# A change to a kernel

A Trainium2 kernel in raw Bass. Each change is traced through the code before it is run; then its result is given, and at the end why.

## The inputs

From the reference program:

~~~python
kernel_name = 'mk_adj_preln_d4_adj_r2_2770e9'
~~~

The reference program's inputs, by name, type and shape:

~~~text
x: float32 [16, 512, 128]
adj: float32 [512, 512]
L0_gnn_alpha_train: float32 [512]
L0_gnn_w: float32 [128, 128]
L0_gnn_d: float32 [128]
L0_gnn_fc_in_w: float32 [128, 128]
L0_gnn_fc_in_b: float32 [128]
L1_gnn_W1: float32 [128, 128]
L1_gnn_b1: float32 [128]
L1_gnn_W2: float32 [128, 128]
L1_gnn_b2: float32 [128]
L2_gnn_W1: float32 [256, 128]
L2_gnn_b1: float32 [256]
L2_gnn_g1: float32 [256]
L2_gnn_be1: float32 [256]
L2_gnn_W2: float32 [128, 256]
L2_gnn_b2: float32 [128]
L2_gnn_g2: float32 [128]
L2_gnn_be2: float32 [128]
L3_gnn_Wg0: float32 [128, 128]
L3_gnn_bg0: float32 [128]
L3_gnn_Wg1: float32 [128, 128]
L3_gnn_bg1: float32 [128]
L3_gnn_Wih: float32 [4, 512, 128]
L3_gnn_Whh: float32 [4, 512, 128]
L3_gnn_bih: float32 [4, 512]
L3_gnn_bhh: float32 [4, 512]
~~~

## The kernel

This version passes the check below. Parts that the changes do not touch are left out, as marked.

~~~python
from contextlib import ExitStack, contextmanager
import numpy as np
import concourse.bass as bass
from concourse import mybir
F32 = mybir.dt.float32
U32 = mybir.dt.uint32
ALU = mybir.AluOpType
ACT = mybir.ActivationFunctionType
AX = mybir.AxisListType
ds = bass.ds
P = 128
NB = 16
N = 512
KB = N // P
D = 128
EULER = 8
# ... lines 17 to 21 left out
NEWTON = 8
# ... lines 23 to 26 left out
EPS = 1e-5
SKIPS = 4
PANEL = 16
PANELS = N // PANEL
NS = 2 * PANEL
# ... lines 32 to 38 stand in the diff
UNITS = sum(NB // nbt // 2 * p for p, nbt, _ in LSTM_PLAN)
def gate_order(k):
    return (0, 2, 3) if k == 0 else (0, 2, 1, 3)
def gates_upto(k):
    return 0 if k == 0 else 4 * k - 1
def gates_before(p):
    return sum(NB // nbt // 2 * gates_upto(q) for q, nbt, _ in LSTM_PLAN if q < p)
def parts_before(p):
    return sum(NB // nbt // 2 * 4 * (q - 1) for q, nbt, _ in LSTM_PLAN if q < p)
TILES = 8 + 4 * EULER
def tile_of(t):
    g, r = divmod(t, TILES)
    if r < 4:
        return g, None, r
    return g, EULER - (r - 4) // 4, r % 4
# ... lines 54 to 63 stand in the diff
        self.scalar[r].append(key)
        self.seen[key] = r
# ... lines 66 to 86 stand in the diff
        g, k, j = tile_of(t)
        free = [("tile", t - 4)] if t >= 4 else [last]
        if k is None:
            if j == 0:
                for h in range(8):
# ... lines 92 to 106 stand in the diff
    return {TOP: (2, 2), TOP + 1: (1, 4)}.get(lv, (KB, 1))
COLS = {}
def _pack(name, n):
    COLS[name] = (sum(c for _, c in COLS.values()), n)
for _name, _n in (("alpha", KB), ("d", 1), ("fcb", 1), ("b1", 1), ("l2b1", 2), ("l2g1", 2), ("l2be1", 2),
# ... lines 112 to 114 left out
class Chain:
    def __init__(self, eng, sem):
        self.eng, self.sem, self.n = eng, sem, 0
    def go(self, ins):
        ins.then_inc(self.sem, 1)
        self.n += 1
    def step(self, ins):
        self.go(ins)
        self.wait()
    def mark(self, ins):
        self.go(ins)
        return self.n
    def need(self, n):
        self.eng.wait_ge(self.sem, n)
# ... lines 129 to 141 left out
def build(nc, t, out):
    with ExitStack() as ctx:
        def sb(name, shape, dt=F32):
            return ctx.enter_context(nc.sbuf_tensor(name, shape, dt))
        def sem(name):
            return ctx.enter_context(nc.semaphore(name))
        X = sb("X", [P, NB, KB, D])
# ... lines 149 to 158 left out
        LT = sb("LT", [P, KB, N])
# ... lines 160 to 163 left out
        ones = sb("ones", [P, P])
# ... lines 165 to 168 left out
        G = sb("G", [P, EULER, D])
        cols = sb("cols", [P, NCOLS])
        rows = sb("rows", [P, 4, D])
        sm = sb("sm", [P, 64, 4])
        stat = sb("stat", [P, 2, NB, 6])
        lnst = sb("lnst", [P, NB * KB, 6])
# ... lines 175 to 181 stand in the diff
        step2 = sb("step2", [P, KB, 2])
# ... lines 183 to 192 stand in the diff
        WT = [sb(f"WT{u}", [P, KB, D])[:, :, :] for u in range(2)]
        rsrow = sb("rsrow", [P, N])
        bn = sb("bn", [P, 16])
        ps = ctx.enter_context(nc.psum_tensor("ps", [P, 8, 512], F32))
        Hf = H[:, :, :, :].rearrange("p b k d -> p (b k d)")
        def big(base, k):
            return base[:, k * KB * N:(k + 1) * KB * N].rearrange("p (k n) -> p k n", k=KB)
        DO, RR, TT, LE = (big(Hf, k) for k in range(4))
# ... lines 201 to 207 stand in the diff
        SI = AS[:, :, :, P:ROW]
        def blocks_of(row):
            return row.rearrange("p (c q t) -> p q c t", q=QUADS, t=QUAD)
        def four(x):
            return x.unsqueeze(2).broadcast_to([P, x.shape[1], QUADS])
# ... lines 213 to 215 left out
        drow, erow_s = DO[:, 2, :], DO[:, 3, :]
# ... lines 217 to 224 left out
        ST = x0T[:, :, :].rearrange("p q n -> p (q n)")[:, 0:9 * (D + 1)].rearrange("p (k e) -> p k e", k=9)
        DTI = x0T[:, 3, N - D:N]
        w_of = WT
        def r_row(k):
            return (urow, qrow)[k // 4][0:1, (k % 4) * D:(k % 4 + 1) * D]
        def state(k):
            return B1 if k % 2 == 0 else B0
        wcol = {k: cols[:, o:o + n] for k, (o, n) in COLS.items()}
        W = {n: wts[:, k, :] for k, n in enumerate(
            ("fcT", "wT", "W1", "W2", "l2W1a", "l2W1b", "l2W2a", "l2W2b", "Wg0", "Wg1", "fc", "M2"))}
        ident = same[:, 0, :]
# ... lines 236 to 258 left out
        S = {n: sem(n) for n in names}
# ... lines 260 to 276 left out
        table = lnst[:, :, :].rearrange("p a b -> p (a b)")
# ... lines 278 to 292 left out
        MU = [SOf[:, 48 + 4 * n:52 + 4 * n] for n in range(2)]
# ... lines 294 to 328 left out
        def _(sp):
# ... lines 330 to 337 left out
            sp.dma_start(table[:, 0:NEED], t["dc"]).then_inc(S["dc_loaded"], 16)
# ... lines 339 to 346 left out
        def _(pe):
# ... lines 348 to 352 left out
            for k in range(KB):
                m = mm(ps[:, 0, :], ones[:], adjT[:, k, :], start=(k == 0), stop=(k == KB - 1))
            m.then_inc(S["pre_row"], 1)
            for k in range(2):
                pe.wait_ge(S["pre_diag"], k + 1)
                mm(ps[:, 1 + k, :], ones[:], (qrow, urow)[k][:], start=True, stop=True).then_inc(S["pre_row2"], 1)
            pe.wait_ge(S["pre_diag"], 3)
# ... lines 360 to 370 stand in the diff
                       start=False, stop=(a > 0), skip_group_check=True)
                if a == 0:
                    m = mm(ps[:, 4, 0:D], ident, DTI, start=False, stop=True, skip_group_check=True)
                if a == (t + 1) // 3:
                    m.then_inc(S["table_ps"], 1)
            def out_part(a):
                pe.wait_ge(S["table_sb"], EULER + 1)
                if a < 2:
                    for k in range(4 * a, 4 * a + 4):
                        turn(ps[:, 4 + k // 4, (k % 4) * D:(k % 4 + 1) * D], ST[:, k, 0:D])
                else:
                    for k in range(4 * a - 8, 4 * a - 4):
                        m = mm(ps[0:1, 6 + k // 4, (k % 4) * D:(k % 4 + 1) * D], ST[:, k, D:D + 1], ident,
# ... lines 384 to 402 stand in the diff
                if part == 0:
                    if t >= 4:
                        pe.wait_ge(S["eu_sb"], t - 3)
                    else:
                        pe.wait_ge(S["w_tile_sb"], EULER + 1)
                if k is None:
                    pe.wait_ge(S["x0_ready"], 8 * g + 2 * j + 2)
                    for nb in range(2 * part, 2 * part + 2):
                        m = turn(ps[:, bank, nb * P:(nb + 1) * P], B0[:, j, nb, :])
# ... lines 412 to 450 stand in the diff
            def keep_clock(n):
                if n:
                    mm(ps[:, 7, 0:n], ident, eye[:, 0, 0:n], start=True, stop=True)
# ... lines 454 to 476 stand in the diff
            def pivot_row(r):
# ... lines 478 to 484 stand in the diff
                pe.wait_ge(S["zu_ready"], (p + 1) * PANEL - 1)
# ... lines 486 to 503 stand in the diff
                    reflect(r, r % PANEL, r // P)
                if p < PANELS - 1:
                    panel_update(p)
            pe.wait_ge(S["x_ready"], N - 1)
            pe.wait_ge(S["e_ready"], N - 1)
            pe.wait_ge(S["zu_ready"], N - 2)
            mm(ps[:, 1, QUAD:QUAD + NS - 1], spread(XYEG[:, 1], KB - 1, 2), SI[:, KB - 1, 0, 0:NS - 1],
               start=True, stop=True).then_inc(S["coef_ps"], 1)
            pe.wait_ge(S["dots_in"], N - 1)
            mm(ps[:, 3, 0:1], ones[:], dots[:, 0:1], start=True, stop=True).then_inc(S["dots_ps"], 1)
# ... lines 514 to 615 left out
            with pe.Fori(0, NB // 2) as i:
# ... lines 617 to 622 left out
                for s in range(2):
                    pe.wait_ge(S["agg_sb"], 2 * i + s + 1)
                    mm(ps[:, 4 * s + 1, :], W["W1"], AG[:, s, :], start=True, stop=True).then_inc(S["h1_ps"], 1)
# ... lines 626 to 703 left out
            for p, nbt, nw in LSTM_PLAN:
                turns = NB // nbt // 2
                M = nbt * nw
# ... lines 707 to 735 left out
        def _(pool):
# ... lines 737 to 745 left out
            g_ = nc.gpsimd
            pool.wait_ge(S["loaded"], 16 * LOADS)
            g_.memset(x0T[:, :, :], 0.0).then_inc(S["table_in"], 1)
            g_.tensor_copy(XYEG[:, 1, :, 2:3], eye[:, :, 1:2]).then_inc(S["e_ready"], 1)
            for b in range(KB):
                step(g_.memset(QT[:, b, :], 0.0))
                m = g_.tensor_copy(QT[:, b, b * P:(b + 1) * P], ident)
                if b < KB - 1:
                    go(m)
                else:
                    m.then_inc(S["qt_zero"], 1)
            g_.tensor_scalar(above, below, -1.0, None, ALU.mult).then_inc(S["above_ready"], 1)
            def reflect(r, j, k):
# ... lines 759 to 774 stand in the diff
                xb = X[:, 4 * g:4 * g + 4, i, :]
                g_.tensor_tensor(xb, xb, B1[:, :, i, :], ALU.add).then_inc(S["x_added"], 1)
            pool.wait_ge(S["above_ready"], 1)
            for p in range(PANELS):
                for r in panel_rows(p):
                    reflect(r, r % PANEL, r // P)
# ... lines 781 to 787 left out
            def merge(lv):
# ... lines 789 to 800 left out
                if lv < LEVELS - 1:
# ... lines 802 to 805 left out
                    to_rows(MMf, FR8, lv, g_.tensor_tensor).then_inc(S["fl_in"], 1)
# ... lines 807 to 821 left out
                g_.tensor_tensor(cn["sk"], a, cn["kept"], ALU.mult).then_inc(S["sign_out"], 1)
                for it in range(NEWTON):
                    mu, mu2 = MU[it % 2], MU[(it + 1) % 2]
                    pool.wait_ge(S["mu_ready"], NEWTON * lv + it + 1)
                    if it == 0:
                        scaled(K8[:, 0:4], cn["right"], 2e-5, ALU.mult, 1.0 - 1e-5, ALU.add)
                        scaled(K8[:, 4:8], cn["right"], 2e-5, ALU.mult, -1.0 - 1e-5, ALU.add)
                        g_.tensor_tensor(grid(LEf, lv), grid(LEf, lv), col_grid(cn["gap4"], lv), ALU.mult).then_inc(S["le_ready"], 1)
# ... lines 830 to 834 left out
                    g_.tensor_tensor(Q6[:, 3, :], Q6[:, 4, :], Q6[:, 5, :], ALU.mult).then_inc(S["pq_ready"], 1)
# ... lines 836 to 840 left out
                    g_.tensor_scalar(mu2, mu2, 0.5, None, ALU.mult).then_inc(S["br_ready"], 1)
# ... lines 842 to 844 left out
                to_rows(MMf, cn["gone"], lv, g_.tensor_tensor).then_inc(S["idg_ready"], 1)
# ... lines 846 to 862 left out
        def _(act):
            fn = nc.scalar.activation
            def ln_root(k):
                act.wait_ge(S["ln_in"], 2 * k + 1)
                fn(lnc[:, 1, :], lnc[:, 0, :], ACT.Sqrt).then_inc(S["ln_root"], 1)
            def ln(k):
                ln_root(k)
                act.wait_ge(S["ln_in"], 2 * k + 2)
                for b in range(NB):
                    for nb in range(KB):
                        c = b * KB + nb
                        m = fn(H[:, b, nb, :], X[:, b, nb, :], ACT.Relu, bias=lnc[:, 3, c:c + 1],
                               scale=lnc[:, 2, c:c + 1])
# ... lines 876 to 879 left out
            fn(sm[:, 2:4, :], sm[:, 0:2, :], ACT.Sqrt).then_inc(S["pre_sqrt_out"], 1)
            def table_fill():
# ... lines 882 to 884 left out
                fn(ST[:, 0, D:D + 1], wcol["fcb"], ACT.Copy).then_inc(S["table_sb"], 1)
            def table_evict(t):
                act.wait_ge(S["table_ps"], t + 1)
                for a in range((t + 1) // 3 + 1):
                    k0, k1 = 3 * a, min(3 * a + 3, t + 2)
                    m = fn(ST[:, k0:k1, :].rearrange("p k e -> p (k e)"), ps[:, 4 + a, 0:(k1 - k0) * (D + 1)], ACT.Copy)
                m.then_inc(S["table_sb"], 1)
            def table_out():
                act.wait_ge(S["table_ps"], EULER + 1)
                fn(G[:, :, :].rearrange("p k e -> p (k e)"), ps[:, 4:6, :].rearrange("p a e -> p (a e)"), ACT.Copy)
                fn(urow[0:1, :], ps[0:1, 6, :], ACT.Copy)
                fn(qrow[0:1, :], ps[0:1, 7, :], ACT.Copy).then_inc(S["table_sb"], 1)
            table_fill()
            ln_root(0)
            def w_evict(u):
                act.wait_ge(S["w_tile_ps"], u + 1)
                fn(w_of[u % 2], ps[:, 4 + u % 2, :].rearrange("p (k d) -> p k d", k=KB), ACT.Copy).then_inc(S["w_tile_sb"], 1)
            def euler_input(i):
# ... lines 903 to 905 left out
                for nb in range(2 * h, 2 * h + 2):
                    c = (4 * g + q) * KB + nb
                    m = fn(B0[:, q, nb, :], X[:, 4 * g + q, nb, :], ACT.Relu, bias=lnc[:, 3, c:c + 1],
                           scale=lnc[:, 2, c:c + 1])
                m.then_inc(S["x0_ready"], 1)
            def euler_evict(t):
                g, k, j = tile_of(t)
                act.wait_ge(S["eu_ps"], t + 1)
                if k is None:
                    fn(x0T[:, j, :], ps[:, 4 + t % 4, :], ACT.Copy).then_inc(S["eu_sb"], 1)
                    return
                if k == EULER and j == 0 and g > 0:
                    act.wait_ge(S["x_added"], KB * g)
                fn(state(k)[:, :, j, :], ps[:, 4 + t % 4, :].rearrange("p (b d) -> p b d", b=4), ACT.Copy)\
# ... lines 920 to 926 stand in the diff
                    elif kind == "out":
                        table_out()
                    elif kind == "w":
                        w_evict(i)
                    elif kind == "input":
# ... lines 932 to 943 stand in the diff
                for r in panel_rows(p):
                    reflect(r, r % PANEL, r // P)
                if p < PANELS - 1:
                    k = (p + 1) * PANEL // P
                    act.wait_ge(S["sit_ps"], p + 1)
                    fn(SIT[:, k * P:N], ps[0:NS, 2, k * P:N], ACT.Copy).then_inc(S["sit_sb"], 1)
            def vectors_turned(lv):
                n = (1, 2, 4)[max(lv - TOP + 1, 0)]
                act.wait_ge(S["vt_ps"], lv + 1)
                if lv < TOP:
                    fn(MM[:, 3, :], ps[:, 2, :], ACT.Copy).then_inc(S["vt_sb"], 1)
                elif lv == TOP:
                    fn(MM[:, 2:4, :], ps[:, 2:4, :], ACT.Copy).then_inc(S["vt_sb"], 1)
                else:
                    fn(MM[:, :, :], ps[:, 0:4, :], ACT.Copy).then_inc(S["vt_sb"], 1)
            def vectors_update(lv):
                act.wait_ge(S["qn_ps"], lv + 1)
                if lv < TOP:
                    blocks16 = flat(QT[:, :, :]).rearrange("p (b n) -> p b n", n=P)[:, 0:16:5, :]
                    fn(blocks16, ps[:, 3, :].rearrange("p (b n) -> p b n", n=P), ACT.Copy).then_inc(S["qn_sb"], 1)
# ... lines 964 to 967 left out
            def merge(lv):
# ... lines 969 to 976 left out
                for it in range(NEWTON):
# ... lines 978 to 980 left out
                    fn(small("root"), small("disc"), ACT.Sqrt).then_inc(S["sqrt_ready"], 1)
                act.wait_ge(S["disc_ready"], lv * (NEWTON + 1) + NEWTON + 1)
                fn(small("root"), small("disc"), ACT.Sqrt).then_inc(S["sqrt_ready"], 1)
            act.wait_ge(S["tables_ready"], 1)
            fn(roots[:, :, 4:8], roots[:, :, 0:4], ACT.Sqrt).then_inc(S["tables_ready"], 1)
# ... lines 986 to 989 left out
            fn(U[:, :, :], ps[:, 0:4, :], ACT.Copy).then_inc(S["z_ready"], 1)
            act.wait_ge(S["x_added"], 4 * KB)
            with act.Fori(0, LOCAL) as l:
                act.wait_ge(S["y_ps"], l + 1)
                fn(XT_[:, 0:2, :], ps[:, 5:7, :], ACT.Copy).then_inc(S["y_sb"], 1)
            for n in range(KB):
                act.wait_ge(S["vtr_ps"], n + 1)
                fn(VTs, ps[:, 7, :], ACT.Copy).then_inc(S["vtr_sb"], 1)
                act.wait_ge(S["wy_ps"], n + 1)
                fn(urow[:], ps[:, 4, :], ACT.Copy).then_inc(S["wy_sb"], 1)
                act.wait_ge(S["w_ps"], n + 1)
                fn(qrow[:], ps[:, 5, :], ACT.Copy).then_inc(S["w_sb"], 1)
            act.wait_ge(S["ut_ps"], 1)
            fn(UT[:, :, :], ps[:, 0:4, :], ACT.Copy).then_inc(S["ut_sb"], 1)
            ln(1)
            with act.Fori(0, NB // 2) as i:
                for s in range(2):
                    act.wait_ge(S["agg_ps"], i * 2 + s + 1)
                    fn(AG[:, s, :], ps[:, 4 * s, :], ACT.Copy).then_inc(S["agg_sb"], 1)
# ... lines 1009 to 1018 left out
            fn(bn[:, 4:6], bn[:, 2:4], ACT.Sqrt).then_inc(S["bn1_root"], 1)
            act.wait_ge(S["bn1_in"], 2)
            with act.Fori(0, NB // 2) as i:
                for s in range(2):
                    act.wait_ge(S["d_y_ps"], i * 2 + s + 1)
                    for h in range(2):
                        fn(RL[:, 2 * s + h, :], ps[:, 4 * s + h, :], ACT.Relu, bias=bn[:, 8 + h:9 + h],
                           scale=bn[:, 6 + h:7 + h]).then_inc(S["d_r_sb"], 1)
            act.wait_ge(S["bn2_in"], 1)
            fn(bn[:, 2:3], bn[:, 1:2], ACT.Sqrt).then_inc(S["bn2_root"], 1)
            act.wait_ge(S["bn2_in"], 2)
            with act.Fori(0, NB // 2) as i:
                for s in range(2):
                    fn(RL[:, s, :], H[:, ds(i * 2 + s, 1), :, :].rearrange("p o k d -> p (o k d)"), ACT.Identity,
                       bias=bn[:, 5:6], scale=bn[:, 4:5]).then_inc(S["e_sb"], 1)
                act.wait_ge(S["e_ps"], i * 2 + 2)
            ln(3)
            with act.Fori(0, NB // 2) as i:
                for s in range(2):
                    act.wait_ge(S["g_agg_ps"], i * 2 + s + 1)
                    fn(RL[:, s, :], ps[:, 4 * s, :], ACT.Copy).then_inc(S["g_agg_sb"], 1)
# ... lines 1040 to 1042 left out
                for s in range(2):
                    act.wait_ge(S["g_agg2_ps"], i * 2 + s + 1)
                    fn(RL[:, 2 + s, :], ps[:, 4 * s + 2, :], ACT.Copy).then_inc(S["g_agg2_sb"], 1)
# ... lines 1046 to 1051 left out
            for p, nbt, nw in LSTM_PLAN:
                turns, M = NB // nbt // 2, nbt * nw
# ... lines 1054 to 1068 left out
        def _(dve):
# ... lines 1070 to 1072 left out
            tt, ts_, stt = v.tensor_tensor, v.tensor_scalar, v.scalar_tensor_tensor
            def ttr(out, a, b, acc, scale=1.0, init=0.0):
                return v.tensor_tensor_reduce(out=out, in0=a, in1=b, scale=scale, scalar=init, op0=ALU.mult,
                                              op1=ALU.add, accum_out=acc)
            def ln(k):
# ... lines 1078 to 1083 left out
                ts_(lnc[:, 0, :], lnmv[:, :, 1], EPS, None, ALU.add).then_inc(S["ln_in"], 1)
                dve.wait_ge(S["ln_root"], k + 1)
                inv_root(lnc[:, 2, :], lnc[:, 0, :], lnc[:, 1, :], lnc[:, 3, :])
                stt(lnc[:, 3, :], lnmv[:, :, 0], -1.0, lnc[:, 2, :], ALU.mult, ALU.mult).then_inc(S["ln_in"], 1)
# ... lines 1088 to 1093 left out
            v.memset(ones[:], 1.0).then_inc(S["ones_ready"], 1)
# ... lines 1095 to 1143 left out
            ts_(urow[:, 0:D], W["wT"], xcol[:, 0:1], None, ALU.mult).then_inc(S["m2_in"], 1)
            dve.wait_ge(S["m2_ps"], 1)
            step(ts_(W["M2"], ident, 1.0 - DT, None, ALU.mult))
            step(stt(W["M2"], ps[:, 4, 0:D], DT, W["M2"], ALU.mult, ALU.add))
            dve.wait_ge(S["pre_row"], 1)
            v.tensor_copy(rsrow[:], ps[:, 0, :]).then_inc(S["lt_ready"], 1)
            tt(lbias[:], wcol["bih"], wcol["bhh"], ALU.add).then_inc(S["lstm_bias"], 1)
            ln(0)
            go(v.memset(V[:], 0.0))
            go(v.memset(ES[:, :, 0], 0.0))
# ... lines 1154 to 1164 stand in the diff
                return tile[:, k:KB, c:c + 1].rearrange("p b o -> p (b o)")
# ... lines 1166 to 1179 stand in the diff
                    if r > 1:
# ... lines 1181 to 1238 stand in the diff
                        go(m)
                    else:
                        m.then_inc(S["g_ready"], 1)
            def a_block(b, k):
                return AS[:, b, :, k * QUAD:P].rearrange("p q (c t) -> p q c t", t=QUAD)
            def panel_update(p):
                k = (p + 1) * PANEL // P
                dve.wait_ge(S["sit_ps"], p + 1)
                dve.wait_ge(S["saved"], (p + 1) * PANEL - 1)
# ... lines 1248 to 1250 left out
                done = sum(KB - (q + 1) * PANEL // P for q in range(p))
                for b in range(k, KB):
                    dve.wait_ge(S["panel_ps"], done + b - k + 1)
                    m = tt(a_block(b, k), a_block(b, k), blocks_of(ps[:, b, k * P:N]), ALU.add)
                    if b == KB - 1:
                        m.then_inc(S["x_ready"], 1)
                    else:
# ... lines 1258 to 1270 stand in the diff
            step(tt(XYEG[:, 1, KB - 1, 3:4], a_column(KB - 1, N - 1), tsc[:, 10:11], ALU.add))
            tt(dots[:, 0:1], XYEG[:, 1, KB - 1, 3:4], XYEG[:, 1, KB - 1, 2:3], ALU.mult).then_inc(S["dots_in"], 1)
            dve.wait_ge(S["saved"], N - 2)
            go(ts_(ES[:, N - 2, 0:1], ps[:, 1, QUAD + NS - 2:QUAD + NS - 1], -1.0, None, ALU.mult))
            dve.wait_ge(S["dots_ps"], N - 1)
            go(v.tensor_copy(drow[:, N - 1:N], ps[:, 3, 0:1]))
            aerow = RR[:, 0, :]
# ... lines 1278 to 1283 stand in the diff
            step(tt(drow, drow, aerow, ALU.subtract))
            v.tensor_reduce(small("t2"), TT[:, 0, :].rearrange("p (b n) -> p b n", b=KB), AX.X, ALU.add).then_inc(S["es_in"], 1)
            step(tt(drow[:, 1:N], drow[:, 1:N], aerow[:, 0:N - 1], ALU.subtract))
            step(tt(TT[:, 1, :].rearrange("p (b n) -> p b n", b=KB), drow.rearrange("p (b n) -> p b n", b=KB),
                    ident.unsqueeze(1).broadcast_to([P, KB, P]), ALU.mult))
            step(v.tensor_reduce(small("D"), TT[:, 1, :].rearrange("p (b n) -> p b n", b=KB), AX.X, ALU.add))
            dve.wait_ge(S["dc_loaded"], 16)
            to_rows(DGf, small("D"), 0, tt).then_inc(S["rhs_ready"], 1)
# ... lines 1292 to 1315 left out
            def merge(lv):
# ... lines 1317 to 1325 left out
                def pair(x):
# ... lines 1327 to 1331 left out
                D_, Ds, gap, o = cn["D"], cn["Ds"], gaps[:, 4 * lv:4 * lv + 4], cn["Ds"]
# ... lines 1333 to 1409 left out
                tt(grid(DOf, lv), poles, col_grid(o, lv), ALU.subtract).then_inc(S["mu_ready"], 1)
# ... lines 1411 to 1416 left out
                for it in range(NEWTON):
                    mu, mu2 = MU[it % 2], MU[(it + 1) % 2]
# ... lines 1419 to 1444 left out
                    tt(QF[:, 1:3, :], QF[:, 1:3, :], pair(UU), ALU.subtract).then_inc(S["a_ready"], 1)
# ... lines 1446 to 1450 left out
                    ts_(cn["disc"], cn["disc"], 1e-34, None, ALU.max).then_inc(S["disc_ready"], 1)
# ... lines 1452 to 1470 left out
                mu = MU[NEWTON % 2]
# ... lines 1472 to 1488 left out
                ts_(cn["disc"], cn["disc"], 1e-34, None, ALU.max).then_inc(S["disc_ready"], 1)
# ... lines 1490 to 1498 left out
                if lv < TOP:
                    own, gone = big_of(VVf, lv), MMf[:, 0:n4]
                elif lv == TOP:
                    own = VVf[:, 0:4 * w].rearrange("p (a q t) -> p a q t", a=2, t=P)[:, :, 0:4:3, :]
                    gone = MMf[:, 0:n4].rearrange("p (a r t) -> p a r t", a=2, r=2)
                else:
                    own = VVf[:, 0:4 * w].rearrange("p (q t) -> p q t", t=P)[:, 0:16:5, :]
                    gone = MMf[:, 0:n4].rearrange("p (a t) -> p a t", a=KB)
                tt(own, own, gone, ALU.add).then_inc(S["v_ready"], 1)
# ... lines 1508 to 1537 left out
            with ch.loop(LOCAL) as l:
# ... lines 1539 to 1541 left out
                mb = m.unsqueeze(1).broadcast_to([P, KB, P])
# ... lines 1543 to 1556 left out
            with dve.Fori(0, NB // 2) as i:
# ... lines 1558 to 1561 left out
                for s in range(2):
                    dve.wait_ge(S["l1_ps"], i * 2 + s + 1)
                    xb = X[:, ds(i * 2 + s, 1), :, :].rearrange("p o k d -> p (o k d)")
# ... lines 1565 to 1604 left out
            with dve.Fori(0, NB // 2) as i:
                for s in range(2):
                    dve.wait_ge(S["e_ps"], i * 2 + s + 1)
                    xb = X[:, ds(i * 2 + s, 1), :, :].rearrange("p o k d -> p (o k d)")
# ... lines 1609 to 1613 left out
            for p, nbt, nw in LSTM_PLAN:
                turns, M = NB // nbt // 2, nbt * nw
# ... lines 1616 to 1641 left out
            with dve.Fori(0, NB // 2) as i:
                for s in range(2):
                    dve.wait_ge(S["out_ps"], i * 2 + s + 1)
                    xb = X[:, ds(i * 2 + s, 1), :, :].rearrange("p o k d -> p (o k d)")
# ... lines 1646 to 1693 left out
~~~

## The check

Each version is built for the chip and then run in the instruction-level simulator with its race detector on. The run must end, and the outputs must be finite and agree with the reference within bounds. A version can fail by a data race, a semaphore race, a deadlock, NaN or inf, wrong values, a read of memory that it has not written, or a refusal by the build. The simulator fills memory that was never written with NaN and refuses most reads of bytes that still belong to an earlier tile.

## Change 1, to the kernel above

~~~diff
--- before.py
+++ after.py
@@ -32,7 +32,9 @@
 QUAD = 32
 QUADS = P // QUAD
 ROW = P + NS + 1
-HEAT = ((512, 512),) * KB
+IDLE = 256
+ROOM = ((2, 2), (2, 2), (2, 1), (1, 1))
+PANEL_ROOM = ((1, 2, 4), (1, 2, 3), (1, 1, 1), (1, 1, 1))
 def panel_rows(p):
     return range(max(1, p * PANEL), min((p + 1) * PANEL, N - 1))
 LSTM_PLAN = [(p, {1: 1, 2: 2, 3: 2, 4: 4}[p], N // p) for p in range(1, SKIPS + 1)]
@@ -54,10 +56,20 @@
 REFLECTIONS = N - 2
 def pivots(r):
     return r - r // PANEL
+def pauses():
+    for p in range(PANELS):
+        for r in panel_rows(p):
+            yield (r, 0), r + 1, ROOM[r // P][0]
+            yield (r, 1), r + 1, ROOM[r // P][1]
+        if p < PANELS - 1:
+            r, k = (p + 1) * PANEL, (p + 1) * PANEL // P
+            for h in range(3):
+                yield (r, 2 + h), r, PANEL_ROOM[k][h]
 class Gaps:
     def __init__(self):
-        self.tensor, self.scalar, self.pool = {}, {r: [] for r in range(REFLECTIONS + 2)}, {r: [] for r in range(REFLECTIONS + 2)}
-        self.gap, self.seen = 0, {}
+        self.slots = [(at, root) for at, root, room in pauses() for _ in range(room)]
+        self.tensor, self.scalar, self.pool = {}, {r: [] for r in range(REFLECTIONS + 4)}, {r: [] for r in range(REFLECTIONS + 4)}
+        self.next, self.seen = 0, {}
     def at(self, key, r):
         while len(self.scalar[r]) > 0:
             r += 1
@@ -66,21 +78,24 @@
         return r
     def unit(self, key, parts):
         for part, needs in enumerate(parts):
-            g = max([self.gap] + [2 * self.seen[n] - 1 for n in needs])
-            self.tensor[g] = key + (part,)
-            self.gap = g + 1
-        return self.at(key, g // 2 + 2)
+            after = max([0] + [self.seen[n] for n in needs])
+            while self.slots[self.next][0] < (after, 1) or after > 0 and self.slots[self.next][0][0] == after and self.slots[self.next][0][1] > 1:
+                self.next += 1
+            at, root = self.slots[self.next]
+            self.tensor.setdefault(at, []).append(key + (part,))
+            self.next += 1
+        return self.at(key, root)
 def plan_gaps():
     p = Gaps()
     p.at(("fill", 0), 0)
     last = ("fill", 0)
     for u in range(EULER):
-        p.unit(("table", u), [[last]] * ((u + 1) // 3 + 1))
+        p.unit(("table", u), [[last]] * (2 * ((u + 1) // 3 + 1)))
         last = ("table", u)
     p.unit(("out", 0), [[last]] * 4)
     last = ("out", 0)
     for u in range(EULER + 1):
-        p.unit(("w", u), [[last]] * KB)
+        p.unit(("w", u), [[last]] * (2 * KB if u > 0 else KB))
         last = ("w", u)
     first = 1
     for t in range(4 * TILES):
@@ -92,15 +107,17 @@
                     first = p.at(("input", 8 * g + h), first) + 1
             p.unit(("tile", t), [free + [("input", 8 * g + 2 * j + 1)]] * 2)
         elif k == EULER:
-            p.unit(("tile", t), [free + [("tile", t - 1 - j)]])
+            p.unit(("tile", t), [free + [("tile", t - 1 - j)]] * 2)
         else:
-            r = p.unit(("tile", t), [free] + [[("tile", t - j - 4 + mb)] for mb in range(KB)] + ([[]] if k == 0 else []))
+            r = p.unit(("tile", t), [free] * 2 + [[("tile", t - j - 4 + mb)] for mb in range(KB) for _ in range(2)]
+                       + ([[]] * 2 if k == 0 else []))
             if k == 0:
                 p.pool[r + 1].append(t)
                 first = r + 1
+    assert max(p.seen.values()) < REFLECTIONS
     return p
 PLAN = plan_gaps()
-EULER_END = max(PLAN.seen.values())
+EULER_END = max(PLAN.seen.values()) + 1
 def width(lv):
     return 2 << lv
 def shape(lv):
@@ -175,7 +192,8 @@
         lnmv = sb("lnmv", [P, NB * KB, 2])
         lnc = sb("lnc", [P, 4, NB * KB])
         xcol = sb("xcol", [P, 4])
-        tsc = sb("tsc", [P, 16])
+        tsc = sb("tsc", [P, 24])
+        PQ = sb("PQ", [P, 2, 4])
         SO = sb("SO", [P, KB, NS])
         TMP = sb("TMP", [P, 2 * KB * NS])
         XYEG = sb("XYEG", [P, 2, KB, 4])
@@ -183,10 +201,10 @@
         xm = sb("xm", [P, KB])
         ymn = sb("ymn", [P, KB])
         sz = sb("sz", [P, KB])
-        jk = sb("jk", [P, KB])
+        jk = sb("jk", [P, 2, KB])
         pick = sb("pick", [P, QUAD])
         jq = sb("jq", [P, KB, QUAD])
-        dots = sb("dots", [P, 1])
+        dots = sb("dots", [P, 2])
         srow_u = sb("srow_u", [P, N])
         urow = sb("urow", [P, N])
         qrow = sb("qrow", [P, N])
@@ -201,7 +219,7 @@
         VV, DG_, MM, XT_ = (big(C[:, :], k) for k in range(4))
         z2row, zrow = DG_[:, 2, :], DG_[:, 3, :]
         VTs = XT_[:, 2, :]
-        ES = RR[:, 2:4, :].rearrange("p a n -> p (a n)").rearrange("p (n t) -> p n t", t=2)
+        ES = RR[:, 1:4, :].rearrange("p a n -> p (a n)").rearrange("p (n t) -> p n t", t=3)
         above = TT
         SIT, SOT = VV[0:NS, 0, :], VV[0:NS, 1, :]
         AS = C[:, KB * N:KB * N + KB * QUADS * ROW].rearrange("p (b q c) -> p b q c", b=KB, q=QUADS)
@@ -360,11 +378,14 @@
             mm(ps[:, 3, :], ones[:], qrow[:], start=True, stop=True).then_inc(S["pre_row2"], 1)
             pe.wait_ge(S["m2_in"], 1)
             mm(ps[:, 4, 0:D], W["wT"], urow[:, 0:D], start=True, stop=True).then_inc(S["m2_ps"], 1)
-            def table_part(t, a):
+            def table_part(t, part):
+                a, half = part // 2, part % 2
                 pe.wait_ge(S["table_sb"], t + 1)
                 k0, k1 = 3 * a, min(3 * a + 3, t + 2)
-                flat_ = ST[:, k0:k1, :].rearrange("p k e -> p (k e)")
-                mm(ps[:, 4 + a, 0:(k1 - k0) * (D + 1)], W["M2"], flat_, start=True, stop=False, skip_group_check=True)
+                if half == 0:
+                    mm(ps[:, 4 + a, 0:(k1 - k0) * (D + 1)], W["M2"], ST[:, k0:k1, :].rearrange("p k e -> p (k e)"),
+                       start=True, stop=False, skip_group_check=True)
+                    return
                 lo = 1 if a == 0 else 0
                 m = mm(ps[:, 4 + a, lo * (D + 1):(k1 - k0) * (D + 1)], ident,
                        ST[:, k0 + lo - 1:k1 - 1, :].rearrange("p k e -> p (k e)"),
@@ -384,19 +405,21 @@
                                start=True, stop=True)
                     if a == 3:
                         m.then_inc(S["table_ps"], 1)
-            def w_part(u, nb):
+            def w_part(u, part):
                 k = EULER - u
+                nb, half = (part, 1) if u == 0 else (part // 2, part % 2)
                 if u == 0:
                     pe.wait_ge(S["table_sb"], EULER + 2)
                 else:
                     pe.wait_ge(S["w_tile_sb"], u)
                 o = ps[:, 4 + u % 2, nb * D:(nb + 1) * D]
                 if u > 0:
-                    for mb in range(KB):
-                        mm(o, LT[:, mb, nb * P:(nb + 1) * P], w_of[(u - 1) % 2][:, mb, :], start=(mb == 0), stop=False)
-                m = mm(o, ones[0:1, :], r_row(k) if u > 0 else rows[0:1, 0, :], start=(u == 0), stop=True)
-                if nb == KB - 1:
-                    m.then_inc(S["w_tile_ps"], 1)
+                    for mb in range(2 * half, 2 * half + 2):
+                        mm(o, LT[:, mb, nb * P:(nb + 1) * P], w_of[(u - 1) % 2][:, mb, :], start=(mb == 0), stop=False, skip_group_check=True)
+                if half == 1:
+                    m = mm(o, ones[0:1, :], r_row(k) if u > 0 else rows[0:1, 0, :], start=(u == 0), stop=True, skip_group_check=True)
+                    if nb == KB - 1:
+                        m.then_inc(S["w_tile_ps"], 1)
             def tile_part(t, part):
                 g, k, j = tile_of(t)
                 bank = 4 + t % 4
@@ -412,39 +435,40 @@
                     if part == 1:
                         m.then_inc(S["eu_ps"], 1)
                     return
-                last = {EULER: 0, 0: 1 + KB}.get(k, KB)
-                if part == 0:
-                    if k == EULER:
+                last = {EULER: 1, 0: 3 + 2 * KB}.get(k, 1 + 2 * KB)
+                half = part % 2
+                some = ps[:, bank, 2 * half * D:2 * (half + 1) * D]
+                if part < 2:
+                    if part == 0 and k == EULER:
                         pe.wait_ge(S["eu_sb"], t - j)
-                    for q in range(4):
+                    for q in range(2 * half, 2 * half + 2):
                         m = mm(ps[:, bank, q * D:(q + 1) * D], x0T[:, q, j * P:(j + 1) * P],
                                W["fcT"] if k == EULER else G[:, k, :], start=(q == 0), stop=(part == last and q == 3), skip_group_check=True)
-                elif part <= KB:
-                    mb = part - 1
-                    pe.wait_ge(S["eu_sb"], t - j - 4 + mb + 1)
-                    m = mm(ps[:, bank, :], LT[:, mb, j * P:(j + 1) * P], state(k + 1)[:, :, mb, :],
+                elif part < 2 + 2 * KB:
+                    mb = (part - 2) // 2
+                    if half == 0:
+                        pe.wait_ge(S["eu_sb"], t - j - 4 + mb + 1)
+                    m = mm(some, LT[:, mb, j * P:(j + 1) * P], state(k + 1)[:, 2 * half:2 * half + 2, mb, :],
                            start=False, stop=(part == last), skip_group_check=True)
                 else:
-                    m = mm(ps[:, bank, :], ident, w_of[EULER % 2][:, j, :].unsqueeze(1).broadcast_to([P, 4, D]),
-                           start=False, stop=True, skip_group_check=True)
+                    m = mm(some, ident, w_of[EULER % 2][:, j, :].unsqueeze(1).broadcast_to([P, 2, D]),
+                           start=False, stop=(part == last), skip_group_check=True)
                 if part == last:
                     m.then_inc(S["eu_ps"], 1)
             def pause(r, h):
-                piece = PLAN.tensor.get(2 * (r - 1) + h)
-                if piece is None:
-                    if r > EULER_END:
-                        pe.wait_ge(S["eu_sb"], 4 * TILES)
-                        keep_clock(HEAT[r // P][h])
-                    return
-                kind, i, part = piece
-                if kind == "table":
-                    table_part(i, part)
-                elif kind == "out":
-                    out_part(part)
-                elif kind == "w":
-                    w_part(i, part)
-                else:
-                    tile_part(i, part)
+                pieces = PLAN.tensor.get((r, h), [])
+                if len(pieces) == 0 and r > EULER_END:
+                    pe.wait_ge(S["eu_sb"], 4 * TILES)
+                    keep_clock(IDLE)
+                for kind, i, part in pieces:
+                    if kind == "table":
+                        table_part(i, part)
+                    elif kind == "out":
+                        out_part(part)
+                    elif kind == "w":
+                        w_part(i, part)
+                    else:
+                        tile_part(i, part)
             pe.wait_ge(S["lt_ready"], 1)
             def spread(tile, b, c):
                 return tile[:, b, c:c + 1].broadcast_to([P, P])
@@ -454,23 +478,18 @@
             def reflect(r, j, k):
                 n, c = 2 * j + 1, (KB - k) * QUAD
                 pe.wait_ge(S["x_ready"], r)
-                pe.wait_ge(S["e_ready"], r)
-                mm(ps[:, 0, c + n:c + n + 1], spread(XYEG[:, r % 2], k, 2), SI[:, k, 0, 2 * j:2 * j + 1],
-                   start=True, stop=True, skip_group_check=True)
-                if r > 1:
-                    pe.wait_ge(S["zu_ready"], r - 1)
                 for b in range(k, KB):
                     for q in range(QUADS):
                         m = mm(ps[q * QUAD:(q + 1) * QUAD, 0, 0:c + n],
                                SI[:, b, 0, 2 * j:2 * j + 1].broadcast_to([P, QUAD]), AS[:, b, q, k * QUAD:P + n],
                                start=(b == k), stop=(b == KB - 1), skip_group_check=True)
                 m.then_inc(S["row_ps"], 1)
+                mm(ps[:, 1, 0:1], spread(XYEG[:, r % 2], k, 2), SI[:, k, 0, 2 * j:2 * j + 1],
+                   start=True, stop=True).then_inc(S["coef_ps"], 1)
                 pause(r, 0)
-                pe.wait_ge(S["y_ready"], r)
-                pe.wait_ge(S["g_ready"], r)
-                mm(ps[:, 1, 1:3], spread(XYEG[:, r % 2], k, 2), XYEG[:, r % 2, k, 1:4:2], start=True, stop=True).then_inc(S["pivot_ps"], 1)
                 pe.wait_ge(S["dots_in"], r)
-                mm(ps[:, 3, 0:1], ones[:], dots[:], start=True, stop=True).then_inc(S["dots_ps"], 1)
+                mm(ps[:, 3, 0:2], ones[:], dots[:], start=True, stop=True).then_inc(S["dots_ps"], 1)
+                mm(ps[:, 1, 1:2], spread(XYEG[:, r % 2], k, 2), XYEG[:, r % 2, k, 3:4], start=True, stop=True).then_inc(S["pivot_ps"], 1)
                 pause(r, 1)
                 if (r + 1) % PANEL > 0 and r + 1 < N - 1:
                     pivot_row(r + 1)
@@ -478,7 +497,6 @@
                 k, j = r // P, r % PANEL
                 if r > 1:
                     pe.wait_ge(S["zu_ready"], r - 1)
-                pe.wait_ge(S["e_ready"], r)
                 mm(ps[:, 2, 0:2 * j], spread(XYEG[:, r % 2], k, 2), SI[:, k, 0, 0:2 * j], start=True, stop=True).then_inc(S["g_ps"], 1)
             def panel_update(p):
                 k = (p + 1) * PANEL // P
@@ -486,18 +504,22 @@
                 for b in range(k, KB):
                     m = turn(ps[0:NS, 2, b * P:(b + 1) * P], SI[:, b, 0, 0:NS])
                 m.then_inc(S["sit_ps"], 1)
+                pause((p + 1) * PANEL, 2)
                 pe.wait_ge(S["so_done"], (p + 1) * PANEL - 1)
                 for b in range(k, KB):
                     m = turn(ps[0:NS, 3, b * P:(b + 1) * P], SO[:, b, 0:NS])
                 m.then_inc(S["sot_ps"], 1)
+                pause((p + 1) * PANEL, 3)
                 pe.wait_ge(S["sit_sb"], p + 1)
                 pe.wait_ge(S["sot_sb"], p + 1)
                 for b in range(k, KB):
                     mm(ps[:, b, k * P:N], SOT[:, b * P:(b + 1) * P], SIT[:, k * P:N], start=True, stop=True)\
                         .then_inc(S["panel_ps"], 1)
+                pause((p + 1) * PANEL, 4)
             pe.wait_ge(S["tri_zeroed"], 1)
             mm(ps[:, 3, 0:1], ident[:, 0:1].broadcast_to([P, P]), AS[:, 0, 0, 0:1], start=True, stop=True)\
                 .then_inc(S["d0_ps"], 1)
+            pe.wait_ge(S["e_ready"], 1)
             pivot_row(1)
             for p in range(PANELS):
                 for r in panel_rows(p):
@@ -759,16 +781,17 @@
                 this, after = XYEG[:, r % 2, k:KB, :], XYEG[:, (r + 1) % 2, k:KB, :]
                 uz4, turns = SI[:, k:KB, :, 2 * j:2 * j + 2], [P, KB - k, QUADS, 2]
                 pool.wait_ge(S["x_ready"], r)
+                go(g_.tensor_copy(this[:, :, 0:1], SI[:, k:KB, 0, 2 * j:2 * j + 1]))
                 g_.tensor_tensor(xm[:, k:KB].unsqueeze(2), SI[:, k:KB, 0, 2 * j:2 * j + 1], above[:, k:KB, r:r + 1], ALU.mult)\
                     .then_inc(S["xm_ready"], 1)
                 g_.tensor_copy(after[:, :, 2:3], eye[:, k:KB, r + 1:r + 2]).then_inc(S["e_ready"], 1)
-                go(g_.tensor_copy(this[:, :, 0:1], SI[:, k:KB, 0, 2 * j:2 * j + 1]))
                 for t_ in PLAN.pool[r]:
                     add_into_x(t_)
+                pool.wait_ge(S["g_ready"], r)
                 pool.wait_ge(S["beta_ready"], r)
-                pool.wait_ge(S["g_ready"], r)
-                step(g_.tensor_scalar(step2[:, k:KB, :], this[:, :, 2:4], tsc[:, 7:8], None, ALU.mult))
-                g_.tensor_tensor(uz4, step2[:, k:KB, :].unsqueeze(2).broadcast_to(turns), this[:, :, 0:2].unsqueeze(2).broadcast_to(turns), ALU.subtract)                    .then_inc(S["zu_ready"], 1)
+                step(g_.tensor_scalar(step2[:, k:KB, :], this[:, :, 2:4], PQ[:, r % 2, 1:2], None, ALU.mult))
+                g_.tensor_tensor(uz4, step2[:, k:KB, :].unsqueeze(2).broadcast_to(turns), this[:, :, 0:2].unsqueeze(2).broadcast_to(turns), ALU.subtract)\
+                    .then_inc(S["zu_ready"], 1)
             def add_into_x(t_):
                 g, _, i = tile_of(t_)
                 pool.wait_ge(S["eu_sb"], t_ + 1)
@@ -920,7 +943,9 @@
                     .then_inc(S["eu_sb"], 1)
             def reflect(r, j, k):
                 act.wait_ge(S["norm_ready"], r)
-                fn(tsc[:, 1:2], tsc[:, 2:3], ACT.Sqrt).then_inc(S["root_ready"], 1)
+                fn(tsc[:, 2:3], tsc[:, 0:1], ACT.Sqrt).then_inc(S["root_ready"], 1)
+                if j > 0 and r > 1:
+                    keep(r - 1)
                 for kind, i in PLAN.scalar[r]:
                     if kind == "table":
                         table_evict(i)
@@ -932,12 +957,16 @@
                         euler_input(i)
                     else:
                         euler_evict(i)
+                act.wait_ge(S["scale_ready"], r)
                 act.wait_ge(S["zu_ready"], r)
-                act.wait_ge(S["scale_ready"], r)
-                fn(sz[:, k:KB].unsqueeze(2), SI[:, k:KB, 0, 2 * j + 1:2 * j + 2], ACT.Copy, scale=tsc[:, 8:9])
-                fn(SO[:, k:KB, 2 * j + 1:2 * j + 2], SI[:, k:KB, 0, 2 * j:2 * j + 1], ACT.Copy, scale=tsc[:, 8:9])\
+                fn(sz[:, k:KB].unsqueeze(2), SI[:, k:KB, 0, 2 * j + 1:2 * j + 2], ACT.Copy, scale=PQ[:, r % 2, 2:3])
+                fn(SO[:, k:KB, 2 * j + 1:2 * j + 2], SI[:, k:KB, 0, 2 * j:2 * j + 1], ACT.Copy, scale=PQ[:, r % 2, 2:3])\
                     .then_inc(S["scaled"], 1)
-                fn(ES[:, r - 1, :], tsc[:, 7:9], ACT.Copy, scale=-1.0)
+                if j == PANEL - 1 or r == N - 2:
+                    keep(r)
+            def keep(r):
+                k, j = r // P, r % PANEL
+                fn(ES[:, r - 1, :], PQ[:, r % 2, 1:4], ACT.Copy, scale=-1.0)
                 fn(V[:, k:KB, r - 1:r], SI[:, k:KB, 0, 2 * j:2 * j + 1], ACT.Copy).then_inc(S["saved"], 1)
             act.wait_ge(S["tri_zeroed"], 1)
             for p in range(PANELS):
@@ -1154,11 +1183,12 @@
             go(v.memset(ES[:, :, 1], 1.0))
             go(v.memset(SI, 0.0))
             go(v.memset(SO[:], 0.0))
+            go(v.memset(tsc[:], 0.0))
             ch.wait()
             go(v.tensor_reduce(pick[:], ident.rearrange("p (q t) -> p t q", t=QUAD), AX.X, ALU.add))
             step(tt(SI[:, :, :, 2], four(a_column(0, 0)), below[:, :, 0:1].broadcast_to([P, KB, QUADS]), ALU.mult))
-            v.tensor_copy(tsc[:, 0:1], ones[:, 0:1]).then_inc(S["tri_zeroed"], 1)
-            v.tensor_copy(tsc[:, 3:4], ones[:, 0:1]).then_inc(S["x_ready"], 1)
+            v.tensor_copy(tsc[:, 22:23], ones[:, 0:1]).then_inc(S["tri_zeroed"], 1)
+            v.tensor_copy(tsc[:, 23:24], ones[:, 0:1]).then_inc(S["x_ready"], 1)
             dve.wait_ge(S["d0_ps"], 1)
             go(v.tensor_copy(drow[:, 0:1], ps[:, 3, 0:1]))
             def column(tile, k, c):
@@ -1166,14 +1196,18 @@
             def reflect(p, r, j, k):
                 nb, c, n, last = KB - k, (KB - k) * QUAD, 2 * j, j == PANEL - 1 and p < PANELS - 1
                 x, next4, mask = SI[:, k:KB, 0, 2 * j], SI[:, k:KB, :, 2 * j + 2], column(below, k, r)
-                y, xb, yb, szv = XYEG[:, r % 2, k:KB, 1], xm[:, k:KB], ymn[:, k:KB], sz[:, k:KB]
-                n2, x1 = ps[:, 0, c + n:c + n + 1], ps[:, 0, c + n + 1:c + n + 2]
-                xy, y1, g1 = ps[:, 3, 0:1], ps[:, 1, 1:2], ps[:, 1, 2:3]
-                root, nsq, sg, rc, c1, un, mu, ns, nu, uy, cc, k2, tz, uz = (
-                    tsc[:, i:i + 1] for i in (1, 2, 3, 4, 5, 6, 7, 8, 9, 12, 13, 14, 15, 10))
+                y, e, xb, yb, szv = XYEG[:, r % 2, k:KB, 1], XYEG[:, r % 2, k:KB, 2], xm[:, k:KB], ymn[:, k:KB], sz[:, k:KB]
+                n2, x1 = ps[:, 0, c + n:c + n + 1], ps[:, 1, 0:1]
+                xy, y1, g1 = ps[:, 3, 0:1], ps[:, 3, 1:2], ps[:, 1, 1:2]
+                nsq, root, sgx, sg, rc, c1, ns2, sn, uy, cc, tz, uz, k2 = (
+                    tsc[:, i:i + 1] for i in (0, 2, 3, 4, 5, 10, 14, 15, 16, 17, 18, 19, 20))
+                pair, own = PQ[:, r % 2, 0:2], PQ[:, r % 2, 2:4]
+                mu, ns, nu = (PQ[:, r % 2, i:i + 1] for i in (1, 2, 3))
                 terms = TMP[:, 0:nb * (QUAD + n)].rearrange("p (b c) -> p b c", b=nb)
+                near = nb == 1 and j > 0 and r > 1
                 dve.wait_ge(S["row_ps"], r)
                 ts_(nsq, n2, 1e-33, None, ALU.add).then_inc(S["norm_ready"], 1)
+                dve.wait_ge(S["xm_ready"], r)
                 m_prod = ch.mark(tt(terms[:, :, 0:QUAD], ps[:, 0, 0:c].rearrange("p (b c) -> p b c", b=nb),
                                     pick[:].unsqueeze(1).broadcast_to([P, nb, QUAD]), ALU.mult))
                 if j > 0:
@@ -1181,58 +1215,66 @@
                         dve.wait_ge(S["so_done"], r - 1)
                     m_prod = ch.mark(tt(terms[:, :, QUAD:QUAD + n], SO[:, k:KB, 0:n],
                                         ps[:, 0, c:c + n].unsqueeze(1).broadcast_to([P, nb, n]), ALU.mult))
-                go(ts_(sg, x1, 0.0, -0.5, ALU.is_lt, ALU.add))
+                if near:
+                    pivot_column(r, True)
+                dve.wait_ge(S["coef_ps"], r)
+                m_sg = ch.mark(ts_(sg, x1, 0.0, -0.5, ALU.is_lt, ALU.add))
                 ch.need(m_prod)
                 v.tensor_reduce(y, terms, AX.X, ALU.add).then_inc(S["y_ready"], 1)
+                ch.need(m_sg)
+                m_sgx = ch.mark(tt(sgx, x1, sg, ALU.mult))
                 dve.wait_ge(S["root_ready"], r)
                 m_rc = ch.mark(v.reciprocal(rc, root))
                 dve.wait_ge(S["y_ready"], r)
-                ttr(jk[:, k:KB], x, y, dots[:, 0:1]).then_inc(S["dots_in"], 1)
+                if nb == 1:
+                    both = XYEG[:, r % 2, k, :].rearrange("p (t s) -> p s t", s=2)[:, 0, :]
+                    m = tt(dots[:], both, y.broadcast_to([P, 2]), ALU.mult)
+                else:
+                    go(ttr(jk[:, 0, k:KB], x, y, dots[:, 0:1]))
+                    m = ttr(jk[:, 1, k:KB], e, y, dots[:, 1:2])
+                m.then_inc(S["dots_in"], 1)
                 ch.need(m_rc)
                 m_c1 = ch.mark(stt(c1, rc, nsq, root, ALU.mult, ALU.add))
-                if r > 1:
-                    dve.wait_ge(S["saved"], r - 1)
                 ch.need(m_c1)
-                tt(mu, c1, sg, ALU.mult).then_inc(S["beta_ready"], 1)
+                stt(pair, tsc[:, 3:5], c1, tsc[:, 0:2], ALU.mult, ALU.subtract).then_inc(S["beta_ready"], 1)
                 dve.wait_ge(S["beta_ready"], r)
-                m_un = ch.mark(stt(un, x1, mu, mu, ALU.subtract, ALU.mult))
-                ch.need(m_un)
-                v.reciprocal(tsc[:, 8:10], tsc[:, 6:8]).then_inc(S["scale_ready"], 1)
+                v.reciprocal(own, pair).then_inc(S["scale_ready"], 1)
+                dve.wait_ge(S["scale_ready"], r)
+                go(tt(tsc[:, 14:16], own, ns.broadcast_to([P, 2]), ALU.mult))
+                dve.wait_ge(S["dots_ps"], r)
+                m_uy = ch.mark(stt(uy, mu, y1, xy, ALU.mult, ALU.subtract))
+                go(stt(yb, y, nu, mask, ALU.mult, ALU.mult))
                 dve.wait_ge(S["pivot_ps"], r)
                 m_tz = ch.mark(stt(tz, mu, g1, y1, ALU.mult, ALU.subtract))
-                dve.wait_ge(S["dots_ps"], r)
-                m_uy = ch.mark(stt(uy, mu, y1, xy, ALU.mult, ALU.subtract))
-                dve.wait_ge(S["scale_ready"], r)
-                m_yb = ch.mark(stt(yb, y, nu, mask, ALU.mult, ALU.mult))
                 ch.need(m_uy)
-                m_cc = ch.mark(ts_(cc, uy, ns, nu, ALU.mult, ALU.mult))
-                dve.wait_ge(S["xm_ready"], r)
+                m_cc = ch.mark(tt(cc, uy, sn, ALU.mult))
+                ch.need(m_tz)
+                m_uz = ch.mark(stt(uz, tz, mu, uy, ALU.mult, ALU.subtract))
                 ch.need(m_cc)
                 m = stt(next4, four(xb), cc, four(yb), ALU.mult, ALU.add)
                 if last:
                     go(m)
                 else:
                     m.then_inc(S["x_ready"], 1)
-                ch.need(m_tz)
-                m_uz = ch.mark(stt(uz, tz, mu, uy, ALU.mult, ALU.subtract))
-                go(ts_(drow[:, r:r + 1], xy, nu, nu, ALU.mult, ALU.mult))
                 ch.need(m_uz)
-                m_k2 = ch.mark(ts_(k2, uz, ns, ns, ALU.mult, ALU.mult))
+                m_k2 = ch.mark(tt(k2, uz, ns2, ALU.mult))
                 dve.wait_ge(S["scaled"], r)
+                go(v.tensor_copy(drow[:, r:r + 1], xy))
                 ch.need(m_k2)
                 stt(column(SO, k, 2 * j), x, k2, szv, ALU.mult, ALU.add).then_inc(S["so_done"], 1)
-                if not last and r + 1 < N - 1:
+                if not last and r + 1 < N - 1 and nb > 1:
                     pivot_column(r + 1)
-            def pivot_column(r):
+            def pivot_column(r, known=False):
                 k, j = r // P, r % PANEL
                 a = AS[:, :, r % P // QUAD, r // P * QUAD + r % QUAD]
                 if j == 0:
                     dve.wait_ge(S["x_ready"], r)
                     v.tensor_copy(XYEG[:, r % 2, k:KB, 3], a_column(k, r)).then_inc(S["g_ready"], 1)
                     return
-                if r > 1:
-                    dve.wait_ge(S["so_done"], r - 1)
-                dve.wait_ge(S["g_ps"], pivots(r))
+                if not known:
+                    dve.wait_ge(S["g_ps"], pivots(r))
+                    if r > 1:
+                        dve.wait_ge(S["so_done"], r - 1)
                 for b in range(k, KB):
                     m = ttr(jq[:, b, 0:2 * j], SO[:, b, 0:2 * j], ps[:, 2, 0:2 * j], XYEG[:, r % 2, b, 3:4], init=a[:, b:b + 1])
                     if b < KB - 1:
@@ -1258,13 +1300,14 @@
                         go(m)
             for p in range(PANELS):
                 ch.restart()
-                pivot_column(max(1, p * PANEL))
+                r0 = max(1, p * PANEL)
+                pivot_column(r0)
                 for r in panel_rows(p):
                     reflect(p, r, r % PANEL, r // P)
                 if p < PANELS - 1:
                     panel_update(p)
             ch.wait()
-            dve.wait_ge(S["coef_ps"], 1)
+            dve.wait_ge(S["coef_ps"], N - 1)
             dve.wait_ge(S["so_done"], N - 2)
             step(tt(TMP[:, 0:NS - 2], SO[:, KB - 1, 0:NS - 2], ps[:, 1, QUAD:QUAD + NS - 2], ALU.mult))
             step(v.tensor_reduce(tsc[:, 10:11], TMP[:, 0:NS - 2], AX.X, ALU.add))
@@ -1278,6 +1321,8 @@
             ch.wait()
             go(v.tensor_copy(srow_u[:], ES[:, :, 1]))
             step(v.tensor_copy(erow_s, ES[:, :, 0]))
+            step(tt(TT[:, 2, 0:N - 2], ES[:, 0:N - 2, 2], ES[:, 0:N - 2, 2], ALU.mult))
+            step(tt(drow[:, 1:N - 1], drow[:, 1:N - 1], TT[:, 2, 0:N - 2], ALU.mult))
             step(stt(aerow, erow_s, -1.0, erow_s, ALU.mult, ALU.max))
             go(tt(TT[:, 0, :].rearrange("p (b n) -> p b n", b=KB), erow_s.rearrange("p (b n) -> p b n", b=KB),
                   ident.unsqueeze(1).broadcast_to([P, KB, P]), ALU.mult))
~~~

### Trace

1. The hunks, in order.
- `HEAT` becomes `IDLE`, `ROOM`, `PANEL_ROOM`; `pauses()` and `Gaps.unit` give several pieces per pause; `plan_gaps` doubles the parts.
- `tsc` 24 wide, new `PQ` [P,2,4], `jk` [P,2,KB], `dots` [P,2], `ES` three wide from `RR[:, 1:4]`.
- `table_part`, `w_part`, `tile_part` split in halves on banks 4 to 7; `pause` loops.
- PE `reflect`: drops waits on `e_ready`, `zu_ready`, `y_ready`, `g_ready`; x1 goes to `ps[:, 1, 0:1]` with `coef_ps`; `pivot_ps` follows `dots_ps`.
- `pivot_row` drops `e_ready`; pauses in `panel_update`; one `e_ready >= 1` wait.
- Pool `reflect`: the copy into `this[:, :, 0:1]` moves first; mu read from `PQ`.
- ACT `reflect`: new `tsc` columns, `keep(r)` deferred.
- DVE `reflect`: rewritten scalars, `near`, `pivot_column(r, known)`, `saved` wait dropped, `xm_ready` wait moved up; final `coef_ps >= N - 1`; `drow` rescaled.

2. Plan capacity: does the assert hold? Slots by k: 127·4 = 508, 128·4 = 512, 128·3 = 384, 127·2 = 254, plus panel slots 7·7 + 8·6 + 8·3 + 8·3 = 145, total 1803. Parts: table 2·(1+1+2+2+2+3+3+3) = 34, out 4, w 4 + 64 = 68, per group 8 + 8 + 28·10 + 4·12 = 344, four groups 1376; total 1482. Dependencies skip slots. A unit ending in slot (r,0) or (r,1) has root r+1, one ending in a panel slot has root r, and a follower starts at h = 1 of that root, which can lose several slots for each of the 18 serial units. The 128 multi-part tiles mostly need tiles four back and lose little. The margin of 321 looks sufficient; the exact plan cannot be run by hand.

3. Plan deadlock? A unit's eviction sits in ACT `reflect(r+1)` after Sqrt(r+1), and a dependant starts at (r+1, 1) or later. ACT reaches it after `norm_ready >= r+1`, which needs only PE's `row_ps` of r+1, issued before both pauses of r+1. Panel slots (16, 2..4) have root 16; a need with `after == 16` skips them by the second clause of the `while`. The list order (15,0), (15,1), (16,2..4), (16,0) is therefore handled.

4. Halved PSUM groups. The Trainium skill, "PSUM — Partial Sum Buffer", says a first matmul clears the written-bits of its whole bank and a later one without the flag overwrites where bits are clear. In `tile_part` only q = 0 starts; q = 1..3 overwrite their columns, and halves 0:256 and 256:512 then add. `last` is 1, 9 or 11, matching 2, 10 and 12 parts. In `w_part` each nb starts at mb = 0 and finishes before the next nb. Reflect matmuls between halves use banks 0 to 3, and `keep_clock` on bank 7 waits for `eu_sb >= 4 * TILES`. No group loses its bits.

5. Dropped `zu_ready >= r-1` before the row matmul. For j > 0 `pivot_row(r)` has waited for it already; for j = 0 `panel_update` did. Covered.

6. Dropped `e_ready`. `XYEG[:, r % 2, k:, 2]` is written by Pool in reflect r-1, before its `zu_ready` instruction on the same queue. PE waits `zu_ready >= r-1` before reading. The link from the copy to that later instruction is Pool queue order, with a `step` between on the same partitions. DVE waits `xm_ready >= r`, raised later on Pool than the copy. Overwrite side: Pool at r writes column 2 of parity r+1 after `x_ready >= r`. PE's last read is the `pivot_ps` matmul of r-1, and DVE waits `pivot_ps >= r-1` before raising `x_ready`. Ordered, if the detector accepts queue order.

7. Bank 1. The coef matmul r writes column 0 after `x_ready >= r`; DVE's `g1` read (`tz`) of r-1 precedes the `next4` instruction. The pivot matmul follows `dots_in >= r`; the x1 reads `sg` and `sgx` precede the dots instruction. `coef_ps` reaches 510 in the loop and 511 = N-1 at the final matmul, which agrees.

8. Bank 3. DVE reads `xy` in `tensor_copy(drow[:, r:r + 1], xy)` after raising `x_ready`, but the next write waits `dots_in >= r+1`, raised later on DVE. At a panel end the `SOT` transposes wait `so_done`, raised after the copy. No collision.

9. Bank 2 and `near`. For r = 385 (nb = 1, j = 1) `pivot_column(385, True)` skips `g_ps`. PE issued `pivot_row(385)` before the row matmul, and the Trainium skill, "TensorE: Matmul & The Clock Gate", states that matmuls complete in program order, so `row_ps >= 385` covers it. `so_done >= 384` was waited just above. For r = 383, `last` holds, and 384 is handled by `pivot_column(r0)`. Each r gets one `g_ready`. The next write to bank 2 follows `dots_in`.

10. Dropped PE `g_ready`. The pivot matmul reads `XYEG[..., 3]` after `dots_in >= r`. DVE wrote it in `pivot_column(r)`, with `ch.need(m_prod)` and the `y_ready` wait later on the same queue. Complete by then. Pool's old read of column 3, parity r+1, ended at `zu_ready` r-1, which precedes `g_ps` of r+1.

11. `both` for nb = 1. With "(t s)", s = 0 selects columns 0 and 2, x and e. Column 0 is Pool's `go` copy, now ahead of the `xm_ready` instruction that DVE waits for. Shape [P,2] against `y` [P,1] broadcast fits. This is the riskiest new access.

12. `PQ` without the `saved` wait. DVE writes `PQ[:, r % 2]` at r after `root_ready >= r`. Parity r was read by `keep(r-2)`, issued on ACT after Sqrt(r-1) or at the end of r-2, ahead of Sqrt(r). Its last instruction raises `saved`, and DVE also saw `scaled >= r-1`, issued later. Pool's read of mu at r-2 ended before `zu_ready`. `saved` counts: keep(1) at r = 2, up to keep(14) at 15, keep(15) at its end, none at r = 16, keep(16) at 17, keep(510) at the end: 510, in order. `keep(r-1)` reads SI column 2j', complete since `zu_ready`. DVE `panel_update` waits `saved`.

13. Values. pair = (sgx·c1 − nsq, sg·c1 − 0); `tsc[:, 1]` is zero by the memset and is never written. Old un = x1·mu − mu², with mu² = c1²/4 ≈ nsq since c1 ≈ 2·root; x1·mu = sgx·c1. So it is equal up to rounding. `sn` = ns·nu and `ns2` = ns² reproduce cc and k2. `pair` reads `sgx` with the `y_ready`, `m_rc` and `m_c1` waits behind it. y1 = sum of e·y, as before. Sqrt reads column 0 and writes column 2, matching `nsq` and `root`.

14. `ES` over `RR[:, 1:4]`: 1536 = 512·3. Column 2 has no memset, but rows 0..509 are written by `keep` and only `0:N - 2` are read, after `saved >= N - 2`. `drow[1:511]` times nu² pairs r with row r-1; `drow[0]` and `drow[511]` stay. `aerow = RR[:, 0]` is outside `ES`. `TT[:, 2]` is `above`, last read at `xm_ready`. Whether `RR[:, 1]` has another use lies in left-out lines.

15. Weighing. No certain fault follows from the printed lines. The residual risks, in order: a race report on accesses ordered only through a later instruction of the same engine (steps 6, 11, 12), then the plan assert. The riskiest access, `both`, is closed by `dve.wait_ge(S["xm_ready"], r)`. The version is expected to pass.

Verdict before the run: it passes the check (chance of passing: 66 in 100).

### Result

The version passed the check. It also gave the right result on a Trainium2 chip.

## Why change 1 passed

A near version failed with a data race:

~~~text
PsumBankConflict: PSUM bank conflict (core 0): DVE READ(ps) and the earlier PE WRITE(ps) both use PSUM bank 1, partitions 0-31, and nothing orders them: the earlier instruction is PE instruction #9361 and engine DVE is only synchronized with PE instructions through #9359.
Prior Instruction I-11996 :  PE Matmult wait:S[zu_ready]>=510 out=[dt.float32@ps_set+544:[[4096, 128], [1, 31]]] in=[dt.float32@C_set+4108:[[8192, 128], [1, 31]], dt.float32@XYEG_set+30:[[32, 128], [0, 128]]] start_tensor_calc=True stop_tensor_calc=True tile_size=(128, 128) tile_position=(0, 0)  update:S[coef_ps]++1
[cut]
~~~

From that version to this one:

~~~diff
--- before.py
+++ after.py
@@ -1308,5 +1308,5 @@
                     panel_update(p)
             ch.wait()
-            dve.wait_ge(S["coef_ps"], 1)
+            dve.wait_ge(S["coef_ps"], N - 1)
             dve.wait_ge(S["so_done"], N - 2)
             step(tt(TMP[:, 0:NS - 2], SO[:, KB - 1, 0:NS - 2], ps[:, 1, QUAD:QUAD + NS - 2], ALU.mult))
~~~

The change gives `coef_ps` a new incrementer. Each PE `reflect` now ends its matmul into `ps[:, 1, 0:1]` with `.then_inc(S["coef_ps"], 1)`. The rows run r = 1 to N - 2, which gives 510 increments. The matmul after the loops, into `ps[:, 1, QUAD:QUAD + NS - 1]`, is therefore the 511th, and 511 = N - 1.

Before the change that last matmul was the only printed incrementer, so `coef_ps >= 1` meant its completion. With the new increments, 1 is already met at r = 1. The line `dve.wait_ge(S["coef_ps"], N - 1)` restores the order.

The near version kept 1. Its message names PE instruction I-11996, which waits on `zu_ready>=510`, writes 31 columns from offset 544 (512 + 32: bank 1, column `QUAD`) and updates `coef_ps`. DVE is synchronized only through #9359, short of #9361. The reader is likely the `tt` into `TMP` from `ps[:, 1, QUAD:QUAD + NS - 2]`; the message is cut before naming it.

The count comes from the code. The rule comes from the Trainium skill, "PSUM — Partial Sum Buffer": two engines on one bank and quadrant at once raise a collision error and readers can get wrong data. No chip run of the near version is shown.

The trace in hindsight. Step 7 decided it: 510 increments in the loop, 511 = N - 1 at the final matmul. The last step named `both` as the riskiest access, while the near version broke at the `coef_ps` count.

Step 13 holds: `tsc[:, 14:16]` receives ns² and ns·nu, and these columns are `ns2` (14) and `sn` (15). The other counts hold too: 1803 slots, 1482 parts, 510 `saved`. 

The result settles the plan assert (step 2, an estimate), the queue-order doubts of steps 6, 11 and 12 for the detector, and `RR[:, 1]` in step 14, which rested on left-out lines.

To carry over. When a change adds increments of an existing semaphore inside a loop, find every later wait on that semaphore and recount its threshold against the new total, above all where the wait guards a PSUM bank.
